# A change to a kernel

A Trainium2 kernel in raw Bass. Each change is traced through the code before it is run; then its result is given, and at the end why.

## The inputs

From the reference program:

~~~python
kernel_name = 'mk_macaron_d1_jaxref_r4_e87e2b'
~~~

The reference program's inputs, by name, type and shape:

~~~text
L0_attn_x: float32 [16, 512, 256]
L0_attn_Wq: float32 [256, 1024]
L0_attn_bq: float32 [1024]
L0_attn_Wkv: float32 [256, 2048]
L0_attn_bkv: float32 [2048]
L0_attn_Wo: float32 [1024, 256]
L0_attn_bo: float32 [256]
L0_ffn_slot_query: float32 [1, 16, 256]
L0_ffn_d_Wq: float32 [256, 256]
L0_ffn_d_Wk: float32 [256, 256]
L0_ffn_d_Wv: float32 [256, 256]
L0_ffn_d_Wo: float32 [256, 256]
L0_ffn_d_bq: float32 [256]
L0_ffn_d_bk: float32 [256]
L0_ffn_d_bv: float32 [256]
L0_ffn_d_bo: float32 [256]
L0_ffn_c_Wq: float32 [256, 256]
L0_ffn_c_Wk: float32 [256, 256]
L0_ffn_c_Wv: float32 [256, 256]
L0_ffn_c_Wo: float32 [256, 256]
L0_ffn_c_bq: float32 [256]
L0_ffn_c_bk: float32 [256]
L0_ffn_c_bv: float32 [256]
L0_ffn_c_bo: float32 [256]
L0_ffn_e_ln_g: float32 [16, 256]
L0_ffn_e_ln_b: float32 [16, 256]
L0_ffn_e_W1: float32 [16, 256, 1024]
L0_ffn_e_b1: float32 [16, 1024]
L0_ffn_e_Wg: float32 [16, 256, 1024]
L0_ffn_e_bg: float32 [16, 1024]
L0_ffn_e_W2: float32 [16, 1024, 256]
L0_ffn_e_b2: float32 [16, 256]
~~~

## The kernel

This version passes the check below. Parts that the changes do not touch are left out, as marked.

~~~python
from contextlib import ExitStack
import numpy as np
import concourse.bass as bass
from concourse import mybir
F32 = mybir.dt.float32
F32R = mybir.dt.float32r
BF16 = mybir.dt.bfloat16
ALU = mybir.AluOpType
ACT = mybir.ActivationFunctionType
AX = mybir.AxisListType
P = 128
B, S, D = 16, 512, 256
TT = S // P
DC = D // P
FH, FDH = 16, 16
NS = 16
HS = FH * NS
HPC = P // FDH
NE, F = 16, 1024
FK = F // P
AH, ADH = 16, 64
AW = AH * ADH
PAIRS = AH // 2
QUAD = 32
# ... lines 25 to 27 left out
    def __init__(self, sem, per, credit=0):
        self.sem, self.per, self.credit = sem, per, credit
    def at(self, j, n):
        assert n + self.credit >= 1 or not isinstance(j, int) or j * self.per + n + self.credit >= 1
        return j * self.per + (n + self.credit)
# ... lines 33 to 35 left out
def bcast(ap, axis, n):
    shape = list(ap.shape)
    return ap.unsqueeze(axis).broadcast_to(shape[:axis] + [n] + shape[axis:])
# ... lines 39 to 44 left out
        sb = lambda n, sh: s.enter_context(nc.sbuf_tensor(n, sh, F32))
        wq, wkT = sb("su_wq", [P, DC, D]), sb("su_wkT", [P, DC, D])
        sqT, bq, bk = sb("su_sqT", [P, DC, NS]), sb("su_bq", [P, DC]), sb("su_bk", [P, DC])
# ... lines 48 to 117 left out
    body(0, first=True)
# ... lines 119 to 123 left out
    for w, src, bias, bsrc, at in ((ring.w1, io["e_W1"], ring.b1, io["e_b1"], w_in[0]), (ring.wg, io["e_Wg"], ring.bg, io["e_bg"], w_in[1])):
# ... lines 125 to 128 left out
def dispatch_phase(nc, io, g, sem, f, x_dram, at_all, ring, w_in):
# ... lines 130 to 133 left out
    NB = 4
# ... lines 135 to 137 left out
    score_mm, max_s, bias_s, exp_s, recip_s, p_s = (
        c("score_mm", DC, DC), c("max", DC), c("bias", DC), c("exp", DC, DC), c("recip", 1), c("p", DC))
    pt_mm, pt_s, at_mm, at_s = c("pt_mm", 2, 4), c("pt", 2, 2), c("at_mm", 1, NB), c("at", 1, 2)
    with ExitStack() as s:
        sb = lambda nm, sh: s.enter_context(nc.sbuf_tensor(name(nm), sh, F32))
        pb = lambda nm, sh: s.enter_context(nc.psum_tensor(name(nm), sh, F32))
        xin, xn = sb("b_x", [P, 2, TT, D]), sb("b_xn", [P, NB, TT, D])
# ... lines 145 to 147 left out
        nmax, ebias, sums, rinv = (sb(x, [P, DC]) for x in ("b_nmax", "b_ebias", "b_sums", "b_rinv"))
        prob, probT = sb("b_prob", [P, 2, DC, S]), sb("b_probT", [P, TT, HS])
        ps_xt, ps_s = pb("ps_xt", [P, DC, S]), pb("ps_s", [P, DC, S])
        ps_pt, ps_at = pb("ps_pt", [P, TT, HS]), pb("ps_at", [P, 2, DC, HS])
# ... lines 152 to 227 left out
            def transpose_x(v):
                pe.wait_ge(xn_s.sem, xn_s.at(v.u, TT))
                pe.wait_ge(xt_s.sem, xt_s.at(v.u, 0))
                for c in range(DC):
                    for i in range(TT):
                        last = nc.tensor.transpose(ps_xt[:, c, i * P:(i + 1) * P],
                                                   xn[:, v.i, i, c * P:(c + 1) * P], g.ident[:])
                    last.then_inc(xt_mm.sem, 1)
            def scores(v):
                pe.wait_ge(xt_s.sem, xt_s.at(v.u, DC))
                pe.wait_ge(exp_s.sem, exp_s.at(v.u, 0))
                for m in range(DC):
                    for c in range(DC):
                        last = nc.tensor.matmul(ps_s[:, m, :], g.G[:, c, m * P:(m + 1) * P], xnT[:, c, :],
                                                start=(c == 0), stop=(c == DC - 1))
                    last.then_inc(score_mm.sem, 1)
# ... lines 244 to 283 left out
            def exps(v, m):
                act.wait_ge(pt_mm.sem, pt_mm.at(v.u, -2))
                act.wait_ge(bias_s.sem, bias_s.at(v.u, m + 1))
                nc.scalar.activation(prob[:, v.par, m, :], ps_s[:, m, :], ACT.Exp, bias=ebias[:, m:m + 1],
                                     accum_out=sums[:, m:m + 1]).then_inc(exp_s.sem, 1)
# ... lines 289 to 308 left out
    one = lambda x: sem(n(x))
    c = lambda x, per: Count(sem(n(x)), per)
    NP = NE // 2
    R = 2 * QUAD
    tab_in, padded, rows_s, v_mm, v_s, o_mm, o_s = (one(x) for x in ("tab", "pad", "rows", "v_mm", "v", "o_mm", "o"))
# ... lines 314 to 316 left out
    ugT_mm, ugT_s, y_mm, y_s, yT_mm, on_s = c("ugT_mm", 1), c("ugT", 1), c("y_mm", 1), c("y", 1), c("yT_mm", 1), c("on", 1)
    kv_mm, kv_s, bk_s = one("kv_mm"), one("kv"), one("bk")
    with ExitStack() as s:
        sb = lambda nm, sh: s.enter_context(nc.sbuf_tensor(name(nm), sh, F32))
        pb = lambda nm, sh: s.enter_context(nc.psum_tensor(name(nm), sh, F32))
        sq, bo = sb("t_sq", [P, 2, D]), sb("t_bo", [P, D])
        gT, bT, b2T = (sb(x, [P, DC, NE]) for x in ("t_gT", "t_bT", "t_b2T"))
        cwk, cwv = sb("t_cwk", [P, DC, D]), sb("t_cwv", [P, DC, D])
        bk, bv, bk4 = sb("t_bk", [P, DC]), sb("t_bv", [P, DC]), sb("t_bk4", [P, DC])
# ... lines 326 to 330 left out
        oT, onT = sb("t_oT", [P, DC, NE, B]), sb("t_onT", [P, DC, NE, B])
# ... lines 332 to 542 left out
def combine_phase(nc, io, g, sem, f, x_dram, out_dram, kT, vT):
# ... lines 544 to 546 left out
    W, NB = 2, 4
    NK = 2 * B // NB
    tab_in, half_s = sem(n("tab")), sem(n("half"))
# ... lines 550 to 553 left out
    xt_mm, xt_s, s_mm, s1_s, o_mm, pt_s = (c(x, 1, 1) for x in ("xt_mm", "xt", "s_mm", "s1", "o_mm", "pt"))
    nm_s, nmr_s = c("nm", 1), c("nmr", 1)
    max_s, sub_s, exp_s, sum_s, rec_s, p_s, xb_s = (c(x, 1) for x in ("max", "sub", "exp", "sum", "rec", "p", "xb"))
    pt_mm, o_s = c("pt_mm", 1, 2), c("o", 1, NB)
# ... lines 558 to 561 left out
    with ExitStack() as s:
        sb = lambda nm, sh: s.enter_context(nc.sbuf_tensor(name(nm), sh, F32))
        pb = lambda nm, sh: s.enter_context(nc.psum_tensor(name(nm), sh, F32))
        bq, bo, boh = sb("t_bq", [P, DC, P]), sb("t_bo", [P, W, D]), sb("t_boh", [P, W, D])
        xin, xb, xo = sb("b_x", [P, NB, W, D]), sb("b_xb", [P, NB, W, D]), sb("b_xo", [P, 2, W, D])
# ... lines 567 to 571 left out
        s1, prob = sb("b_s1", [P, W, HS]), sb("b_prob", [P, 2, W, HS])
# ... lines 573 to 575 left out
        ps_s, ps_pt, ps_o = pb("ps_s", [P, W, HS]), pb("ps_pt", [P, DC, W * P]), pb("ps_o", [P, 2, W, D])
# ... lines 577 to 579 left out
        def _(sp):
# ... lines 581 to 608 left out
        def _(dve):
# ... lines 610 to 633 left out
            def result(v):
                dve.wait_ge(o_mm.sem, o_mm.at(v.u, 1))
                dve.wait_ge(xb_s.sem, xb_s.at(v.u, 1))
                dve.wait_ge(out_s[v.p].sem, out_s[v.p].at(v.j, 0))
                nc.vector.scalar_tensor_tensor(xo[:, v.p], ps_o[:, v.p], 0.5, xb[:, v.i], ALU.mult, ALU.add)\
                    .then_inc(o_s.sem, 1)
# ... lines 640 to 655 left out
        def _(pool):
            pool.wait_ge(half_s, 1)
            def blocks(v):
# ... lines 659 to 681 left out
        def _(pe):
# ... lines 683 to 705 left out
            def transpose_x(v):
                pe.wait_ge(xn_s.sem, xn_s.at(v.u, W))
                pe.wait_ge(xt_s.sem, xt_s.at(v.u, 0))
                for ch in range(DC):
                    for i in range(W):
                        last = nc.tensor.transpose(ps_xt[:, ch, i * P:(i + 1) * P], xn[:, i, ch * P:(ch + 1) * P], g.ident[:])
                last.then_inc(xt_mm.sem, 1)
            def scores(v):
                pe.wait_ge(xt_s.sem, xt_s.at(v.u, 1))
                pe.wait_ge(g_s.sem, g_s.at(v.j, 1))
                pe.wait_ge(s1_s.sem, s1_s.at(v.u, 0))
                for i in range(W):
                    for ch in range(DC):
                        last = nc.tensor.matmul(ps_s[:, i, :], xnT[:, ch, i * P:(i + 1) * P], G[:, v.jp, ch, :],
                                                start=(ch == 0), stop=(ch == DC - 1))
                last.then_inc(s_mm.sem, 1)
# ... lines 722 to 762 left out
        def _(act):
# ... lines 764 to 774 left out
            def values(v):
                act.wait_ge(gu_mm.sem, gu_mm.at(v.j, 2))
                nc.scalar.copy(U[:, v.jp], ps_u[:]).then_inc(g_s.sem, 1)
# ... lines 778 to 784 left out
            def exps(v):
                act.wait_ge(sub_s.sem, sub_s.at(v.u, 1))
                act.wait_ge(pt_mm.sem, pt_mm.at(v.u, -1))
                nc.scalar.activation(prob[:, v.p], s1[:], ACT.Exp).then_inc(exp_s.sem, 1)
            def copy_p(v):
                act.wait_ge(pt_mm.sem, pt_mm.at(v.u, 1))
                act.wait_ge(o_mm.sem, o_mm.at(v.u, 0))
                nc.scalar.copy(pT[:], ps_pt[:]).then_inc(pt_s.sem, 1)
            def body(k, first=False, last=False):
                for i in range(NB):
# ... lines 795 to 803 left out
                    else:
# ... lines 805 to 809 left out
                        exps(unit(k, i))
# ... lines 811 to 818 left out
def attention_phase(nc, io, g, sem, x_dram, out_dram, ffn_sems):
    NP = PAIRS
    WIDTH = [S - kb * P for kb in range(TT)]
    OFF = {}
    TURNS = (None, ((0, 1), (0, 3)), ((0, 2), (1, 2)), ((1, 1), (1, 3)), ((0, 0),), ((1, 0),))
    at = 0
    for turn in TURNS[1:]:
        for hk in turn:
# ... lines 827 to 845 stand in the diff
    PLACE = [slice(o, o + (qt + 1) * P) for qt, o in enumerate((0, 128, 384, 768))]
    def need(eng, cnt, j, value):
        if isinstance(j, int) and j * cnt.per + value + cnt.credit <= 0:
            return
        eng.wait_ge(cnt.sem, cnt.at(j, value))
    def need_held(eng, cnt, j, value):
        if isinstance(j, int) and j * cnt.per + value + cnt.credit <= 0:
            return
        hold(g, eng, cnt.sem, cnt.at(j, value))
    class Slot:
        def __init__(self, j, p, first, last):
            self.j, self.p, self.first, self.last = j, p, first, last
# ... lines 858 to 865 stand in the diff
                slot(Slot(j, p, False, False))
            for p in range(LEAD):
                slot(Slot(j + 1, p, False, False))
        for p in range(LEAD, NP + LEAD):
            slot(Slot(B - 1, p, False, True))
    with ExitStack() as s:
        sb = lambda nm, sh, dt=F32: s.enter_context(nc.sbuf_tensor(n(nm), sh, dt))
        pb = lambda nm, sh: s.enter_context(nc.psum_tensor(n(nm), sh, F32))
        w_parts = {w: [sb(f"w{w}_{x}", [P, 2048], F32R) for x in ("hi", "lo")] for w in ("q", "k", "v", "o")}
# ... lines 875 to 897 stand in the diff
        block = s.enter_context(nc.Block())
        def products(ps, lhs, rhs):
            terms = [(a, b, ch) for a, b in ((0, 0), (0, 1), (1, 0)) for ch in range(len(lhs[0]))]
            for i, (a, b, ch) in enumerate(terms):
                last = nc.tensor.matmul(ps, lhs[a][ch], rhs[b][ch], start=(i == 0), stop=(i == len(terms) - 1))
            return last
        @block.sync
        def _(sp):
            tiles = lambda dram, j: dram[j].rearrange("(i p) d -> p i d", p=P)
            sp.dma_start(xin[:], tiles(x_dram, 0)).then_inc(x_in.sem, 16)
            def weights(i, w):
                sp.dma_start(w_stage[i].rearrange("p (c n) -> p c n", c=PAIRS if w == "o" else DC),
                             io["a_W" + w].rearrange("(c p) n -> p c n", p=P)).then_inc(w_in[i], 16)
# ... lines 911 to 941 stand in the diff
                if p == NP + OUT0 - 1:
                    need_held(sp, xo_s, j, NP)
                    sp.dma_start(tiles(out_dram, j), xout[:]).then_inc(out_s.sem, 16)
            program(sp, slot)
            sp.wait_ge(out_s.sem, out_s.at(B - 1, 16))
# ... lines 947 to 962 stand in the diff
                nc.gpsimd.tensor_tensor(xres[:, i, :], xres[:, i, :], bo[:], ALU.add).then_inc(xb_s.sem, 1)
# ... lines 964 to 978 stand in the diff
            dve.sem_inc(xo_s.sem, 1)
            def weight_low(i):
                dve.wait_ge(w_hi, i + 1)
                hi, lo = w_parts["qkvo"[i]]
                nc.vector.tensor_tensor(lo[:], w_stage[i], hi[:].bitcast(F32), ALU.subtract).then_inc(w_lo, 1)
            def moments(j):
                dve.wait_ge(x_in.sem, x_in.at(j, 16))
                layernorm_stats(nc, g, dve, xin, stats, mv, TT, stats_s, mom_s, j)
            def normalise(j):
                dve.wait_ge(rstd_s.sem, rstd_s.at(j, 1))
                for i in range(TT):
                    nc.vector.tensor_scalar(xin[:, i, :], xin[:, i, :], mv[:, i, 0:1], rstd[:, i:i + 1],
                                            ALU.subtract, ALU.mult).then_inc(xn_s.sem, 1)
# ... lines 992 to 1006 stand in the diff
                dve.wait_ge(wo_mm.sem, wo_mm.at(j, w + 1))
                if grp % 4 == 0:
                    dve.wait_ge(xb_s.sem, xb_s.at(j, TT * (w // NP + 1)))
# ... lines 1010 to 1044 stand in the diff
                nc.vector.tensor_tensor(oT[1][:, at[0], at[1], :], on[:], oT[0][:, at[0], at[1], :].bitcast(F32), ALU.subtract)\
# ... lines 1046 to 1083 stand in the diff
            normalise(0)
            dve.wait_ge(tab_in, 16 * 7)
            nc.vector.tensor_scalar(bqs[:], bq[:], ADH ** -0.5, None, ALU.mult).then_inc(bqs_s, 1)
# ... lines 1087 to 1092 stand in the diff
            act.sem_inc(out_s.sem, 16)
            def weight_high(i):
                act.wait_ge(w_in[i], 16)
                nc.scalar.copy(w_parts["qkvo"[i]][0][:], w_stage[i]).then_inc(w_hi, 1)
# ... lines 1097 to 1168 stand in the diff
            for i in range(2, 4):
                weight_high(i)
            act.wait_ge(bqs_s, 1)
            program(act, slot)
        @block.tensor
# ... lines 1174 to 1303 stand in the diff
    def __init__(self, sb):
        self.w1, self.wg = sb("w1", [P, 2, 2, DC, F]), sb("wg", [P, 2, 2, DC, F])
        self.w2 = sb("w2", [P, 2, 2, FK, D])
# ... lines 1307 to 1309 left out
def macaron_block(nc, io):
    sems = ExitStack()
    with sems, ExitStack() as s:
# ... lines 1313 to 1317 left out
        sb = lambda nm, sh: s.enter_context(nc.sbuf_tensor("sh_" + nm, sh, F32))
        g = Shared()
        g.ident, g.blkmask = sb("ident", [P, P]), sb("blkmask", [P, P])
        g.mhalf = sb("mhalf", [P, TT])
        g.G, g.cb = sb("G", [P, DC, HS]), sb("cb", [P, DC])
        g.wv_pad, g.bv_pad = sb("wv_pad", [P, DC, FH, QUAD]), sb("bv_pad", [P, 4])
        g.wo_pad = sb("wo_pad", [P, 4, D])
# ... lines 1325 to 1329 left out
        with nc.Block() as block:
            @block.gpsimd
            def _(pool):
# ... lines 1333 to 1335 left out
        def ffn(f, src, dst):
            with ExitStack() as t:
                kT = t.enter_context(nc.sbuf_tensor(f"ffn{f}_kT", [P, DC, NS, B], F32))
                vT = t.enter_context(nc.sbuf_tensor(f"ffn{f}_vT", [P, DC, NS, B], F32))
                with ExitStack() as u:
                    at_all = u.enter_context(nc.sbuf_tensor(f"ffn{f}_at", [P, DC, HS, B], F32))
                    ring = ExpertRing(lambda n, sh: u.enter_context(nc.sbuf_tensor(f"ffn{f}_{n}", sh, F32)))
                    w_in = [[sem(f"ex_{w}_in{i}") for i in range(2)] for w in ("w1", "wg", "w2")]
# ... lines 1344 to 1350 left out
def _rotary_order():
    half = ADH // 2
    return np.concatenate([np.arange(0, 16), half + np.arange(0, 16), np.arange(16, 32), half + np.arange(16, 32)])
def _rotary_tables():
    inv = (np.float32(1.0) / np.float32(10000.0) ** (np.arange(0, ADH, 2, dtype=np.float32) / np.float32(ADH))).astype(np.float32)
# ... lines 1356 to 1358 left out
    cos, sin = np.cos(ang)[:, freq].T, np.sin(ang)[:, freq].T * sign[:, None]
    return (np.ascontiguousarray(np.tile(t, (2, 1)).astype(np.float32)) for t in (cos, sin))
def kernel(**inputs):
# ... lines 1362 to 1365 left out
    cols = lambda v: np.ascontiguousarray(v.reshape(-1, P).T)
    rows = lambda v: np.ascontiguousarray(np.broadcast_to(v, (P,) + v.shape))
    byexp = lambda v: np.ascontiguousarray(v.reshape(NE, DC, P).transpose(2, 1, 0))
    pairs = lambda v: np.ascontiguousarray(np.broadcast_to(v[:, None, :], (NE, QUAD, F)).reshape(NE // 2, 2 * QUAD, F))
    order = _rotary_order()
    perm = lambda v: np.ascontiguousarray(v.reshape(-1, AH, ADH)[:, :, order].reshape(v.shape))
    cos, sin = _rotary_tables()
    bv_pad = np.zeros((4, 4, QUAD), np.float32)
    bv_pad[:, :, :FDH] = a["d_bv"].reshape(4, 4, FDH)
    wk, wv = a["a_Wkv"][:, :AW], a["a_Wkv"][:, AW:]
# ... lines 1376 to 1395 left out
    io = {k: nc.dram_tensor("in_" + k, v.shape, mybir.dt.from_np(v.dtype), kind="ExternalInput").ap() for k, v in arrays.items()}
# ... lines 1397 to 1400 left out
~~~

## The check

Each version is built for the chip and then run in the instruction-level simulator with its race detector on. The run must end, and the outputs must be finite and agree with the reference within bounds. A version can fail by a data race, a semaphore race, a deadlock, NaN or inf, wrong values, a read of memory that it has not written, or a refusal by the build. The simulator fills memory that was never written with NaN and refuses most reads of bytes that still belong to an earlier tile.

## Change 1, to the kernel above

~~~diff
--- before.py
+++ after.py
@@ -827,19 +827,20 @@
             OFF[hk] = at
             at += WIDTH[hk[1]]
     FULL = sum(WIDTH)
-    X_LOAD, X_STATS, X_TURN, XRES, OUT0, LEAD = 4, 5, 6, 1, 4, 4
+    X_LOAD, X_TURN, XRES, OUT0, LEAD = 4, 5, 1, 4, 4
+    UNITS = (((3, 0),), ((2, 0),), ((1, 0), (0, 2 * P)))
     n = lambda x: f"att_{x}"
     c = lambda x, per, credit=0: Count(sem(n(x)), per, credit)
     one = lambda x: sem(n(x))
-    tab_in, w_hi, w_lo, bqs_s = (one(x) for x in ("tab", "w_hi", "w_lo", "bqs"))
+    tab_in, w_hi, w_lo, bqs_s, bo_mm, bo_s = (one(x) for x in ("tab", "w_hi", "w_lo", "bqs", "bo_mm", "bo"))
     w_in = [one(f"w{w}_in") for w in "qkvo"]
     x_in, xres_in, out_s = c("x_in", 16), c("xres_in", 16), c("out", 16, 16)
     stats_s, mom_s, veps_s, rstd_s, xn_s = c("stats", TT), c("moments", TT), c("veps", 1), c("rstd", 1), c("xn", TT)
     xt_mm, xhi_s, xlo_s = c("xt_mm", DC), c("xhi", DC), c("xlo", DC)
-    z_mm, z_s, swap_s, sin_s, sum_s, hi_s, lo_s = (
-        [c(f"{x}_{w}", per * NP) for w in "qk"]
-        for x, per in (("z_mm", 1), ("z", 1), ("swap", 128), ("sin", 1), ("sum", 1), ("hi", 1), ("lo", 1)))
-    s_mm, mask_s, max_s, exp_s, rec_s = c("s_mm", 4 * NP), c("mask", 4 * NP), c("max", 4 * NP), c("exp", 8 * NP), c("rec", NP)
+    z_mm, z_s, sin_s, sum_s, hi_s, lo_s = ([c(f"{x}_{w}", NP) for w in "qk"] for x in ("z_mm", "z", "sin", "sum", "hi", "lo"))
+    swap_s = [c(f"swap{i}", 64 * NP) for i in range(2)]
+    s_mm, mask_s, max_s, exp_s = c("s_mm", 3 * NP), c("mask", 3 * NP), c("max", 4 * NP), c("exp", 8 * NP)
+    inv_s, rec_s = c("inv", NP), c("rec", NP)
     pt_mm, pta_s, ptv_s, pv_mm = c("pt_mm", 6 * NP), c("pta", 4 * NP), c("ptv", 2 * NP), c("pv_mm", NP)
     on_s, ohi_s, olo_s = c("on", NP), c("ohi", NP), c("olo", NP)
     v_mm, v_s, wo_mm, xb_s, xo_s = c("v_mm", NP), c("v", NP), c("wo_mm", NP, 1), c("xb", TT), c("xo", NP, 1)
@@ -858,8 +859,16 @@
             self.at = p % NP
         def has(self, q):
             return (q >= 0 or not self.first) and (q < NP or not self.last)
+        def values(self):
+            if self.at == X_TURN:
+                return [u for u in (self.p + 1, self.p + 2) if self.has(u)]
+            if self.at == X_TURN + 1:
+                return []
+            return [self.p + 1] if self.has(self.p + 1) else []
+        def output(self):
+            return self.p >= OUT0 or not self.first
     def program(eng, slot):
-        for p in range(-1, LEAD):
+        for p in range(-2, LEAD):
             slot(Slot(0, p, True, False))
         with eng.Fori(0, B - 1) as j:
             for p in range(LEAD, NP):
@@ -875,23 +884,28 @@
         split = lambda w: [t[:].rearrange("p (c n) -> p c n", c=(PAIRS if w == "o" else DC)) for t in w_parts[w]]
         wq, wk, wv, wo = (split(w) for w in ("q", "k", "v", "o"))
         cos, sin = sb("cos", [P, S]), sb("sin", [P, S])
-        bq, bqs, bk = sb("bq", [P, PAIRS]), sb("bqs", [P, PAIRS]), sb("bk", [P, PAIRS])
-        bv, bo = sb("bv", [P, AW]), sb("bo", [P, D])
+        bq, bqs, bk, bvc = (sb(x, [P, PAIRS]) for x in ("bq", "bqs", "bk", "bvc"))
+        bo = sb("bo", [P, D])
         masked = sb("masked", [P, P], BF16)
         xin, xres, acc, xout = (sb(x, [P, TT, D]) for x in ("x", "xres", "acc", "xout"))
         stats, mv, veps, rstd = sb("st", [P, TT, 6]), sb("mv", [P, TT, 2]), sb("ve", [P, TT]), sb("rs", [P, TT])
         xT = [sb(f"xT_{x}", [P, DC, S], F32R) for x in ("hi", "lo")]
         v = sb("v_sb", [P, 2, TT, 2 * P])
-        z, zs = sb("z_sb", [P, 2, S]), sb("zs", [P, 2, S])
+        z, zs = sb("z_sb", [P, 2, 2, S]), sb("zs", [P, 2, 2, S])
         qk = [[sb(f"{w}T_{x}", [P, 2, S], F32R) for x in ("hi", "lo")] for w in "qk"]
         prob = sb("prob", [P, 2, 2, FULL])
-        nmax, sums, rinv = sb("nmax", [P, 2, TT, 2]), sb("sums", [P, 2, TT, 2]), sb("rinv", [P, TT, 2, ADH])
+        nmax, sums = sb("nmax", [P, 2, TT, 2]), sb("sums", [P, 2, TT, 2])
+        rsum, rinv = sb("rsum", [P, TT, 2]), sb("rinv", [P, TT, 2, ADH])
         probT = sb("probT", [P, 2 * FULL])
         R, on = sb("R", [P, 2, S]), sb("on", [P, S])
         oT = [sb(f"oT_{x}", [P, 2, 2, S], F32R) for x in ("hi", "lo")]
         ps_s = [pb(f"ps_s{i}", [P, 2, S]) for i in range(2)]
         ps_z = [pb(f"ps_z{i}", [P, S]) for i in range(2)]
-        ps_pt, ps_pv = pb("ps_pt", [P, S]), pb("ps_pv", [P, S])
+        ps_p = [pb(f"ps_p{i}", [P, S]) for i in range(2)]
+        turn_bank = lambda p, k: ps_p[(p + k) % 2]
+        mix_bank = lambda p: ps_p[p % 2]
+        v_bank = lambda u: ps_z[1 if u % NP == X_TURN + 2 else 0]
+        out_bank = lambda w: ps_z[0 if (w + OUT0) % NP == X_TURN else 1]
         flat = prob[:].rearrange("p a h n -> p (a h n)")
         w_stage = [flat[:, 0:2048], flat[:, 2048:4096], v[:].rearrange("p a t n -> p (a t n)"), probT[:, 0:2048]]
         of_head = lambda hh: slice(hh * ADH, (hh + 1) * ADH)
@@ -911,31 +925,29 @@
             for i, w in enumerate("qk"):
                 weights(i, w)
             for dst, src in ((bq[:], io["a_bq"]), (bk[:], io["a_bk"]), (cos[:], io["cos"]), (sin[:], io["sin"]),
-                             (masked[:], io["masked"]), (bv[:], io["a_bv"]), (bo[:], io["a_bo"])):
+                             (masked[:], io["masked"]), (bo[:], io["a_bo"])):
                 sp.dma_start(dst, src).then_inc(tab_in, 16)
+            sp.dma_start(bvc[:], io["a_bv"][0].rearrange("(q p) -> p q", p=P), allow_slow_non_contiguous=True).then_inc(tab_in, 16)
             for i, w in enumerate("vo"):
                 weights(2 + i, w)
             for h in ffn_sems:
                 sp.sem_clear(h)
-            def swap(j, p, i):
-                need_held(sp, z_s[i], j, p + 1)
+            def swap(j, u):
+                for part in z_s:
+                    need_held(sp, part, j, u + 1)
                 for at in range(0, P, 32):
                     for a, b in ((at, at + 16), (at + 16, at)):
-                        sp.dma_start(zs[a:a + 16, i, :], z[b:b + 16, i, :]).then_inc(swap_s[i].sem, 16)
+                        sp.dma_start(zs[a:a + 16, u % 2], z[b:b + 16, u % 2]).then_inc(swap_s[u % 2].sem, 16)
             def slot(t):
                 j, p = t.j, t.p
-                if t.at == NP - 1 and t.has(p + 1):
-                    swap(j, p + 1, 0)
-                if t.has(p + 1):
-                    swap(j, p + 1, 1)
-                if t.at != X_TURN and t.has(p + 2):
-                    swap(j, p + 2, 0)
                 if p == XRES:
                     need_held(sp, xo_s, j, 2 - NP)
                     sp.dma_start(xres[:], tiles(x_dram, j)).then_inc(xres_in.sem, 16)
                 if p == X_LOAD and not t.last:
                     need_held(sp, xt_mm, j, DC)
                     sp.dma_start(xin[:], tiles(x_dram, j + 1)).then_inc(x_in.sem, 16)
+                if t.has(p + 2):
+                    swap(j, p + 2)
                 if p == OUT0 - 1 and not t.first:
                     need_held(sp, xo_s, j, 0)
                     sp.dma_start(tiles(out_dram, j - 1), xout[:]).then_inc(out_s.sem, 16)
@@ -947,16 +959,18 @@
         @block.gpsimd
         def _(pool):
             pool.wait_ge(tab_in, 16 * 7)
-            def rotate(j, p, i):
-                pool.wait_ge(swap_s[i].sem, swap_s[i].at(j, 128 * (p + 1)))
-                nc.gpsimd.tensor_tensor(z[:, i, :], z[:, i, :], cos[:], ALU.mult)
-                nc.gpsimd.tensor_tensor(zs[:, i, :], zs[:, i, :], sin[:], ALU.mult).then_inc(sin_s[i].sem, 1)
-                pool.wait_ge(sin_s[i].sem, sin_s[i].at(j, p + 1))
-                nc.gpsimd.tensor_tensor(z[:, i, :], z[:, i, :], zs[:, i, :], ALU.add).then_inc(sum_s[i].sem, 1)
-            def key_low(j, p):
-                pool.wait_ge(hi_s[1].sem, hi_s[1].at(j, p + 1))
+            def rotate(j, u, i):
+                m = u % 2
+                if i == 1:
+                    pool.wait_ge(swap_s[m].sem, swap_s[m].at(j, 128 * (u // 2 + 1)))
+                nc.gpsimd.tensor_tensor(z[:, m, i, :], z[:, m, i, :], cos[:], ALU.mult)
+                nc.gpsimd.tensor_tensor(zs[:, m, i, :], zs[:, m, i, :], sin[:], ALU.mult).then_inc(sin_s[i].sem, 1)
+                pool.wait_ge(sin_s[i].sem, sin_s[i].at(j, u + 1))
+                nc.gpsimd.tensor_tensor(z[:, m, i, :], z[:, m, i, :], zs[:, m, i, :], ALU.add).then_inc(sum_s[i].sem, 1)
+            def key_low(j, u):
+                pool.wait_ge(hi_s[1].sem, hi_s[1].at(j, u + 1))
                 hi, lo = qk[1]
-                nc.gpsimd.tensor_tensor(lo[:, p % 2, :], z[:, 1, :], hi[:, p % 2, :].bitcast(F32), ALU.subtract)\
+                nc.gpsimd.tensor_tensor(lo[:, u % 2, :], z[:, u % 2, 1, :], hi[:, u % 2, :].bitcast(F32), ALU.subtract)\
                     .then_inc(lo_s[1].sem, 1)
             def residual(j, i):
                 pool.wait_ge(xres_in.sem, xres_in.at(j, 16))
@@ -964,15 +978,16 @@
             def slot(t):
                 j, p = t.j, t.p
                 if t.has(p + 1):
+                    rotate(j, p + 1, 1)
                     rotate(j, p + 1, 0)
-                    rotate(j, p + 1, 1)
                     key_low(j, p + 1)
                 if p in (XRES + 1, XRES + 2):
                     for i in range(2):
                         residual(j, 2 * (p - XRES - 1) + i)
-                if p == X_STATS and not t.last:
+                if p == X_LOAD and not t.last:
                     layernorm_rstd(nc, g, pool, mv, veps, rstd, TT, mom_s, veps_s, rstd_s, j + 1)
             layernorm_rstd(nc, g, pool, mv, veps, rstd, TT, mom_s, veps_s, rstd_s, 0)
+            pool.wait_ge(bo_s, 1)
             program(pool, slot)
         @block.vector
         def _(dve):
@@ -992,15 +1007,8 @@
             def x_low(j):
                 for ch in range(DC):
                     dve.wait_ge(xhi_s.sem, xhi_s.at(j, ch + 1))
-                    nc.vector.tensor_tensor(xT[1][:, ch, :], ps_z[ch][:], xT[0][:, ch, :].bitcast(F32), ALU.subtract)\
+                    nc.vector.tensor_tensor(xT[1][:, ch, :], ps_z[1 - ch][:], xT[0][:, ch, :].bitcast(F32), ALU.subtract)\
                         .then_inc(xlo_s.sem, 1)
-            def values(j, u):
-                ch, half = u // 2, u % 2
-                need(dve, pv_mm, j, 2 * (ch - 2) + 2)
-                dve.wait_ge(v_mm.sem, v_mm.at(j, u + 1))
-                cols = slice((ch % 4) * 2 * P, (ch % 4 + 1) * 2 * P)
-                nc.vector.tensor_tensor(v[:, ch % 2, 2 * half:2 * half + 2, :], ps_z[1][:].rearrange("p (t n) -> p t n", t=2),
-                                        bcast(bv[:, cols], 1, 2), ALU.add).then_inc(v_s.sem, 1)
             def result(j, w):
                 grp, half = w // 2, w % 2
                 t = slice(2 * half, 2 * half + 2)
@@ -1010,35 +1018,37 @@
                 if grp % 4 == 3:
                     dve.wait_ge(out_s.sem, out_s.at(j, 16 * (w // NP)))
                 dst, src = (xout if grp % 4 == 3 else acc), (xres if grp % 4 == 0 else acc)
-                nc.vector.tensor_tensor(dst[:, t, :], ps_z[1][:].rearrange("p (t d) -> p t d", t=2), src[:, t, :], ALU.add)\
+                nc.vector.tensor_tensor(dst[:, t, :], out_bank(w)[:].rearrange("p (t d) -> p t d", t=2), src[:, t, :], ALU.add)\
                     .then_inc(xo_s.sem, 1)
-            def query_low(j, p):
-                dve.wait_ge(hi_s[0].sem, hi_s[0].at(j, p + 1))
+            def query_low(j, u):
+                dve.wait_ge(hi_s[0].sem, hi_s[0].at(j, u + 1))
                 hi, lo = qk[0]
-                nc.vector.tensor_tensor(lo[:, p % 2, :], z[:, 0, :], hi[:, p % 2, :].bitcast(F32), ALU.subtract)\
+                nc.vector.tensor_tensor(lo[:, u % 2, :], z[:, u % 2, 0, :], hi[:, u % 2, :].bitcast(F32), ALU.subtract)\
                     .then_inc(lo_s[0].sem, 1)
             def largest(j, p, i):
-                qt, ps = TT - 1 - i, ps_s[i % 2]
-                diagonal = ps[:, :, qt * P:(qt + 1) * P]
-                dve.wait_ge(s_mm.sem, s_mm.at(j, 4 * p + i + 1))
-                nc.vector.tensor_tensor(diagonal, diagonal, bcast(masked[:], 1, 2), ALU.add).then_inc(mask_s.sem, 1)
-                dve.wait_ge(mask_s.sem, mask_s.at(j, 4 * p + i + 1))
-                nc.vector.tensor_reduce(nmax[:, p % 2, qt, :], ps[:, :, 0:(qt + 1) * P], AX.X, ALU.max, negate=True)\
-                    .then_inc(max_s.sem, 1)
+                ps, tiles = ps_s[(3 * p + i) % 2], UNITS[i]
+                (qt, at), blocks = tiles[0], len(tiles)
+                diagonal = ps[:, :, at + qt * P:at + (qt + blocks) * P].rearrange("p h (b k) -> p h b k", k=P)
+                dve.wait_ge(s_mm.sem, s_mm.at(j, 3 * p + i + 1))
+                nc.vector.tensor_tensor(diagonal, diagonal, bcast(bcast(masked[:], 1, blocks), 1, 2), ALU.add).then_inc(mask_s.sem, 1)
+                dve.wait_ge(mask_s.sem, mask_s.at(j, 3 * p + i + 1))
+                for qt, at in tiles:
+                    nc.vector.tensor_reduce(nmax[:, p % 2, qt, :], ps[:, :, at:at + (qt + 1) * P], AX.X, ALU.max, negate=True)\
+                        .then_inc(max_s.sem, 1)
             def reciprocals(j, p):
                 dve.wait_ge(exp_s.sem, exp_s.at(j, 8 * p + 8))
-                need(dve, pt_mm, j, 6 * (p - 1) + 1)
-                nc.vector.reciprocal(rinv[:], bcast(sums[:, p % 2], 3, ADH)).then_inc(rec_s.sem, 1)
+                need(dve, rec_s, j, p)
+                nc.vector.reciprocal(rsum[:], sums[:, p % 2]).then_inc(inv_s.sem, 1)
             def copy_pt(j, p, k):
                 need(dve, pv_mm, j, p)
                 dve.wait_ge(pt_mm.sem, pt_mm.at(j, 6 * p + k + 1))
                 a = OFF[TURNS[k][0]]
-                nc.vector.tensor_copy(probT[:, a:a + S], ps_pt[:]).then_inc(ptv_s.sem, 1)
+                nc.vector.tensor_copy(probT[:, a:a + S], turn_bank(p, k)[:]).then_inc(ptv_s.sem, 1)
             def divide(j, p):
                 dve.wait_ge(pv_mm.sem, pv_mm.at(j, p + 1))
                 dve.wait_ge(pta_s.sem, pta_s.at(j, 4 * p + 1))
                 need(dve, ohi_s, j, p)
-                nc.vector.tensor_tensor(on[:], ps_pv[:], R[:, p % 2, :], ALU.mult).then_inc(on_s.sem, 1)
+                nc.vector.tensor_tensor(on[:], mix_bank(p)[:], R[:, p % 2, :], ALU.mult).then_inc(on_s.sem, 1)
             def low_part(j, p):
                 dve.wait_ge(ohi_s.sem, ohi_s.at(j, p + 1))
                 at = (p // 2) % 2, p % 2
@@ -1046,38 +1056,31 @@
                     .then_inc(olo_s.sem, 1)
             def slot(t):
                 j, p = t.j, t.p
+                if t.has(p):
+                    largest(j, p, 0)
                 if t.has(p - 1):
                     reciprocals(j, p - 1)
                 if t.has(p):
-                    largest(j, p, 0)
+                    largest(j, p, 1)
+                if t.has(p - 2):
+                    divide(j, p - 2)
+                if p == X_TURN + 1 and not t.last:
+                    x_low(j + 1)
                 if p == X_TURN and not t.last:
                     normalise(j + 1)
-                if t.has(p - 2):
-                    divide(j, p - 2)
-                if t.has(p):
-                    largest(j, p, 1)
-                if t.at != NP - 1 and t.has(p + 1):
-                    query_low(j, p + 1)
                 if t.has(p - 2):
                     low_part(j, p - 2)
                 if t.has(p - 1):
                     copy_pt(j, p - 1, 1)
+                    copy_pt(j, p - 1, 3)
                 if t.has(p):
                     largest(j, p, 2)
-                if t.at == NP - 1 and t.has(p + 1):
+                if t.has(p + 1):
                     query_low(j, p + 1)
-                if t.has(p + 1):
-                    values(j, p + 1)
-                if p == X_STATS and not t.last:
+                if t.output():
+                    result(j, p - OUT0)
+                if p == X_LOAD and not t.last:
                     moments(j + 1)
-                if t.has(p - 1):
-                    copy_pt(j, p - 1, 3)
-                if p >= OUT0 or not t.first:
-                    result(j, p - OUT0)
-                if t.has(p):
-                    largest(j, p, 3)
-                if p == X_TURN and not t.last:
-                    x_low(j + 1)
             moments(0)
             for i in range(2):
                 weight_low(i)
@@ -1087,6 +1090,8 @@
             x_low(0)
             for i in range(2, 4):
                 weight_low(i)
+            dve.wait_ge(bo_mm, 1)
+            nc.vector.tensor_tensor(bo[:], ps_p[0][:, 0:D], bo[:], ALU.add).then_inc(bo_s, 1)
             program(dve, slot)
         @block.scalar
         def _(act):
@@ -1097,72 +1102,83 @@
             def x_high(j):
                 for ch in range(DC):
                     act.wait_ge(xt_mm.sem, xt_mm.at(j, ch + 1))
-                    nc.scalar.copy(xT[0][:, ch, :], ps_z[ch][:]).then_inc(xhi_s.sem, 1)
-            def evacuate(j, p, i):
-                act.wait_ge(z_mm[i].sem, z_mm[i].at(j, p + 1))
-                need(act, lo_s[i], j, p)
-                at = p % NP
-                nc.scalar.activation(z[:, i, :], ps_z[0][:], ACT.Identity, bias=(bqs, bk)[i][:, at:at + 1],
+                    nc.scalar.copy(xT[0][:, ch, :], ps_z[1 - ch][:]).then_inc(xhi_s.sem, 1)
+            def evacuate(j, u, i):
+                act.wait_ge(z_mm[i].sem, z_mm[i].at(j, u + 1))
+                need(act, lo_s[i], j, u - 1)
+                at = u % NP
+                nc.scalar.activation(z[:, u % 2, i, :], ps_z[i][:], ACT.Identity, bias=(bqs, bk)[i][:, at:at + 1],
                                      scale=(ADH ** -0.5, 1.0)[i]).then_inc(z_s[i].sem, 1)
-            def high(j, p, i):
-                act.wait_ge(sum_s[i].sem, sum_s[i].at(j, p + 1))
-                need(act, s_mm, j, 4 * (p - 1))
-                nc.scalar.copy(qk[i][0][:, p % 2, :], z[:, i, :]).then_inc(hi_s[i].sem, 1)
-            def exps(j, p, i):
-                qt = TT - 1 - i
+            def high(j, u, i):
+                act.wait_ge(sum_s[i].sem, sum_s[i].at(j, u + 1))
+                need(act, s_mm, j, 3 * (u - 1))
+                nc.scalar.copy(qk[i][0][:, u % 2, :], z[:, u % 2, i, :]).then_inc(hi_s[i].sem, 1)
+            def exps(j, p, qt):
+                i = min(TT - 1 - qt, 2)
+                ps, at = ps_s[(3 * p + i) % 2], dict(UNITS[i])[qt]
                 need(act, pt_mm, j, 6 * (p - 1))
-                act.wait_ge(max_s.sem, max_s.at(j, 4 * p + i + 1))
+                act.wait_ge(max_s.sem, max_s.at(j, 4 * p + TT - qt))
                 for hh in range(2):
-                    nc.scalar.activation(prob[:, p % 2, hh, PLACE[qt]], ps_s[i % 2][:, hh, 0:(qt + 1) * P], ACT.Exp,
+                    nc.scalar.activation(prob[:, p % 2, hh, PLACE[qt]], ps[:, hh, at:at + (qt + 1) * P], ACT.Exp,
                                          bias=nmax[:, p % 2, qt, hh:hh + 1],
                                          accum_out=sums[:, p % 2, qt, hh:hh + 1]).then_inc(exp_s.sem, 1)
+            def spread(j, p):
+                act.wait_ge(inv_s.sem, inv_s.at(j, p + 1))
+                need(act, pt_mm, j, 6 * (p - 1) + 1)
+                nc.scalar.copy(rinv[:], bcast(rsum[:], 3, ADH)).then_inc(rec_s.sem, 1)
+            def values(j, u):
+                ck, half = u // 2, u % 2
+                act.wait_ge(v_mm.sem, v_mm.at(j, u + 1))
+                need(act, pv_mm, j, 2 * (ck - 2) + 2)
+                nc.scalar.copy(v[:, ck % 2, 2 * half:2 * half + 2, :], v_bank(u)[:].rearrange("p (t n) -> p t n", t=2))\
+                    .then_inc(v_s.sem, 1)
             def copy_r(j, p):
                 need(act, on_s, j, p - 1)
                 act.wait_ge(pt_mm.sem, pt_mm.at(j, 6 * p + 1))
-                nc.scalar.copy(R[:, p % 2, :], ps_pt[:]).then_inc(pta_s.sem, 1)
+                nc.scalar.copy(R[:, p % 2, :], turn_bank(p, 0)[:]).then_inc(pta_s.sem, 1)
             def copy_pt(j, p, k):
                 need(act, pv_mm, j, p)
                 act.wait_ge(pt_mm.sem, pt_mm.at(j, 6 * p + k + 1))
                 a = OFF[TURNS[k][0]]
-                nc.scalar.copy(probT[:, a:a + S], ps_pt[:]).then_inc(pta_s.sem, 1)
+                nc.scalar.copy(probT[:, a:a + S], turn_bank(p, k)[:]).then_inc(pta_s.sem, 1)
             def high_part(j, p):
                 act.wait_ge(on_s.sem, on_s.at(j, p + 1))
                 need(act, wo_mm, j, 2 * (p // 2) - 2)
                 nc.scalar.copy(oT[0][:, (p // 2) % 2, p % 2, :], on[:]).then_inc(ohi_s.sem, 1)
             def slot(t):
                 j, p = t.j, t.p
-                if t.at == NP - 1 and t.has(p + 1):
-                    evacuate(j, p + 1, 0)
-                if t.has(p + 1):
-                    evacuate(j, p + 1, 1)
+                if p == X_TURN + 1 and not t.last:
+                    x_high(j + 1)
                 if t.has(p):
-                    exps(j, p, 0)
-                if t.at != NP - 1 and t.has(p + 1):
-                    high(j, p + 1, 0)
+                    exps(j, p, 3)
+                if t.has(p - 1):
+                    spread(j, p - 1)
+                if t.has(p):
+                    exps(j, p, 2)
                 if t.has(p - 2):
                     high_part(j, p - 2)
+                if t.has(p + 2):
+                    evacuate(j, p + 2, 0)
                 if t.has(p - 1):
                     copy_r(j, p - 1)
-                if t.has(p):
-                    exps(j, p, 1)
-                if t.at == NP - 1 and t.has(p + 1):
-                    high(j, p + 1, 0)
-                if t.at != X_TURN and t.has(p + 2):
-                    evacuate(j, p + 2, 0)
-                if t.has(p):
-                    exps(j, p, 2)
-                if t.has(p - 1):
-                    copy_pt(j, p - 1, 2)
+                if t.has(p + 2):
+                    evacuate(j, p + 2, 1)
                 if t.has(p + 1):
                     high(j, p + 1, 1)
                 if t.has(p - 1):
+                    copy_pt(j, p - 1, 2)
+                for u in t.values():
+                    values(j, u)
+                if t.has(p + 1):
+                    high(j, p + 1, 0)
+                if t.has(p):
+                    exps(j, p, 1)
+                if t.has(p - 1):
                     copy_pt(j, p - 1, 4)
                 if t.has(p):
-                    exps(j, p, 3)
+                    exps(j, p, 0)
                 if t.has(p - 1):
                     copy_pt(j, p - 1, 5)
-                if p == X_TURN and not t.last:
-                    x_high(j + 1)
             for i in range(2):
                 weight_high(i)
             x_high(0)
@@ -1174,130 +1190,148 @@
         def _(pe):
             pe.sem_inc(wo_mm.sem, 1)
             pe.wait_ge(tab_in, 16 * 7)
-            def transpose_x(j):
+            def transpose_x(j, first=False):
                 pe.wait_ge(xn_s.sem, xn_s.at(j, TT))
-                need(pe, z_s[1], j, 0)
-                need(pe, xo_s, j, X_TURN - OUT0 + 1 - NP)
                 for ch in range(DC):
+                    if not first:
+                        cnt, value = ((v_s, 0), (xo_s, X_TURN - OUT0 + 1 - NP))[ch]
+                        pe.wait_ge(cnt.sem, cnt.at(j, value))
                     for i in range(TT):
-                        last = nc.tensor.transpose(ps_z[ch][:, i * P:(i + 1) * P], xin[:, i, ch * P:(ch + 1) * P], g.ident[:])
+                        last = nc.tensor.transpose(ps_z[1 - ch][:, i * P:(i + 1) * P], xin[:, i, ch * P:(ch + 1) * P], g.ident[:])
                     last.then_inc(xt_mm.sem, 1)
-            def project(j, p, i):
-                at = p % NP
-                if i == 1:
-                    need(pe, z_s[0], j, p + 1)
-                elif at == 0:
-                    pe.wait_ge(xlo_s.sem, xlo_s.at(j, DC * (p // NP + 1)))
+            def output_bias():
+                pe.wait_ge(w_in[3], 16)
+                raw = w_stage[3].rearrange("p (c n) -> p c n", c=PAIRS)
+                for q in range(PAIRS):
+                    last = nc.tensor.matmul(ps_p[0][:, 0:D], bvc[:, q:q + 1].broadcast_to([P, P]), raw[:, q, :],
+                                            start=(q == 0), stop=(q == PAIRS - 1))
+                last.then_inc(bo_mm, 1)
+            def project(t, u, i):
+                j, at = t.j, u % NP
+                if at == 0:
+                    pe.wait_ge(xlo_s.sem, xlo_s.at(j, DC * (u // NP + 1)))
+                elif i == 0:
+                    if at == 1:
+                        need(pe, z_s[0], j, u)
+                    else:
+                        need(pe, v_s, j, u - 1)
                 else:
-                    need(pe, z_s[1], j, p)
+                    need(pe, xo_s, j, u - 2 - OUT0)
+                    if t.first:
+                        need(pe, z_s[1], j, u)
                 w = (wq, wk)[i]
-                products(ps_z[0][:], [[part[:, ch, at * P:(at + 1) * P] for ch in range(DC)] for part in w],
+                products(ps_z[i][:], [[part[:, ch, at * P:(at + 1) * P] for ch in range(DC)] for part in w],
                          [[part[:, ch, :] for ch in range(DC)] for part in xT]).then_inc(z_mm[i].sem, 1)
-            def values(j, u):
-                ck, half = u // 2, u % 2
-                if u % NP == 0:
-                    pe.wait_ge(xlo_s.sem, xlo_s.at(j, DC * (u // NP + 1)))
-                else:
-                    need(pe, xo_s, j, u - 1 - OUT0)
+            def values(t, u, half):
+                ck, side, second = u // 2, u % 2, v_bank(u) is ps_z[1]
+                if half == 0:
+                    part = z_s[1 if second else 0]
+                    pe.wait_ge(part.sem, part.at(t.j, u + (1 if second else 2) if t.has(u + 1) else u + 1))
                 cols = slice((ck % 4) * 2 * P, (ck % 4 + 1) * 2 * P)
-                for k in range(2):
-                    at = slice((2 * half + k) * P, (2 * half + k + 1) * P)
-                    out = products(ps_z[1][:, k * 2 * P:(k + 1) * 2 * P], [[part[:, ch, at] for ch in range(DC)] for part in xT],
-                                   [[part[:, ch, cols] for ch in range(DC)] for part in wv])
-                out.then_inc(v_mm.sem, 1)
+                at = slice((2 * side + half) * P, (2 * side + half + 1) * P)
+                out = products(v_bank(u)[:, half * 2 * P:(half + 1) * 2 * P], [[part[:, ch, at] for ch in range(DC)] for part in xT],
+                               [[part[:, ch, cols] for ch in range(DC)] for part in wv])
+                if half == 1:
+                    out.then_inc(v_mm.sem, 1)
             def scores(j, p, i):
-                qt, ps = TT - 1 - i, ps_s[i % 2]
+                ps = ps_s[(3 * p + i) % 2]
                 if i == 0:
                     for part in lo_s:
                         pe.wait_ge(part.sem, part.at(j, p + 1))
-                need(pe, exp_s, j, 8 * p + 2 * i - 2)
-                wide = max((qt + 1) * P, 2 * P)
+                need(pe, exp_s, j, 8 * p + (-4, 0, 2)[i])
                 q, k = qk
-                for m, (a, b) in enumerate(((0, 0), (0, 1), (1, 0))):
-                    for hh in range(2):
-                        last = nc.tensor.matmul(ps[:, hh, 0:wide], q[a][of_head(hh), p % 2, qt * P:(qt + 1) * P],
-                                                k[b][of_head(hh), p % 2, 0:wide], start=(m == 0), stop=(m == 2))
+                for qt, at in UNITS[i]:
+                    wide = max((qt + 1) * P, 2 * P)
+                    for m, (a, b) in enumerate(((0, 0), (0, 1), (1, 0))):
+                        for hh in range(2):
+                            last = nc.tensor.matmul(ps[:, hh, at:at + wide], q[a][of_head(hh), p % 2, qt * P:(qt + 1) * P],
+                                                    k[b][of_head(hh), p % 2, 0:wide], start=(m == 0), stop=(m == 2))
                 last.then_inc(s_mm.sem, 1)
             def spread_sums(j, p):
                 pe.wait_ge(rec_s.sem, rec_s.at(j, p + 1))
-                need(pe, pta_s, j, 4 * p)
                 for qt in range(TT):
-                    last = nc.tensor.transpose(ps_pt[:, qt * P:(qt + 1) * P], rinv[:, qt].rearrange("p h e -> p (h e)"), g.ident[:])
+                    last = nc.tensor.transpose(turn_bank(p, 0)[:, qt * P:(qt + 1) * P], rinv[:, qt].rearrange("p h e -> p (h e)"), g.ident[:])
                 last.then_inc(pt_mm.sem, 1)
             def transposes(j, p, k):
                 if k == 1:
-                    pe.wait_ge(exp_s.sem, exp_s.at(j, 8 * p + 8))
-                if k in (2, 4):
-                    pe.wait_ge(ptv_s.sem, ptv_s.at(j, 2 * p + k // 2))
+                    need(pe, on_s, j, p)
+                elif k in (2, 4):
+                    pe.wait_ge(pta_s.sem, pta_s.at(j, 4 * p + k // 2))
                 else:
-                    pe.wait_ge(pta_s.sem, pta_s.at(j, 4 * p + (k + 1) // 2))
+                    pe.wait_ge(ptv_s.sem, ptv_s.at(j, 2 * p + (k - 1) // 2))
                 at = 0
                 for hh, kb in TURNS[k]:
                     for qt in range(kb, TT):
-                        last = nc.tensor.transpose(ps_pt[:, at:at + P], prob[:, p % 2, hh, PLACE[qt]][:, kb * P:(kb + 1) * P], g.ident[:])
+                        last = nc.tensor.transpose(turn_bank(p, k)[:, at:at + P], prob[:, p % 2, hh, PLACE[qt]][:, kb * P:(kb + 1) * P], g.ident[:])
                         at += P
                 last.then_inc(pt_mm.sem, 1)
             def mix(j, p):
                 pe.wait_ge(pta_s.sem, pta_s.at(j, 4 * p + 4))
                 pe.wait_ge(ptv_s.sem, ptv_s.at(j, 2 * p + 2))
                 pe.wait_ge(v_s.sem, v_s.at(j, 2 * (p // 2) + 2))
-                need(pe, on_s, j, p)
                 for kb in range(TT):
                     for hh in range(2):
                         col = (p % 2) * P + hh * ADH
-                        last = nc.tensor.matmul(ps_pv[of_head(hh), kb * P:S], v[:, (p // 2) % 2, kb, col:col + ADH],
+                        last = nc.tensor.matmul(mix_bank(p)[of_head(hh), kb * P:S], v[:, (p // 2) % 2, kb, col:col + ADH],
                                                 probT[:, OFF[hh, kb]:OFF[hh, kb] + WIDTH[kb]], start=(kb == 0), stop=(kb == TT - 1))
                 last.then_inc(pv_mm.sem, 1)
-            def output(j, w, values_before):
+            def output(t, w, k):
                 grp, half = w // 2, w % 2
-                pe.wait_ge(olo_s.sem, olo_s.at(j, 2 * grp + 2))
-                if values_before:
-                    pe.wait_ge(v_s.sem, v_s.at(j, w + OUT0 + 2))
-                else:
-                    pe.wait_ge(xo_s.sem, xo_s.at(j, w))
-                for k in range(2):
-                    at = slice((2 * half + k) * P, (2 * half + k + 1) * P)
-                    pairs = [(2 * grp + m) % NP for m in range(2)]
-                    out = products(ps_z[1][:, k * D:(k + 1) * D], [[part[:, grp % 2, m, at] for m in range(2)] for part in oT],
-                                   [[part[:, q, :] for q in pairs] for part in wo])
-                out.then_inc(wo_mm.sem, 1)
+                if k == 0:
+                    pe.wait_ge(olo_s.sem, olo_s.at(t.j, 2 * grp + 2))
+                    if t.at == X_TURN or t.last and t.p == X_TURN + 1:
+                        pe.wait_ge(v_s.sem, v_s.at(t.j, t.p + 2))
+                    elif t.last and t.p > X_TURN + 1:
+                        pe.wait_ge(xo_s.sem, xo_s.at(t.j, w))
+                    else:
+                        pe.wait_ge(z_s[1].sem, z_s[1].at(t.j, t.p + 3))
+                at = slice((2 * half + k) * P, (2 * half + k + 1) * P)
+                pairs = [(2 * grp + m) % NP for m in range(2)]
+                out = products(out_bank(w)[:, k * D:(k + 1) * D], [[part[:, grp % 2, m, at] for m in range(2)] for part in oT],
+                               [[part[:, q, :] for q in pairs] for part in wo])
+                if k == 1:
+                    out.then_inc(wo_mm.sem, 1)
             def slot(t):
                 j, p = t.j, t.p
+                first_value, turned, out = t.values()[0:1], t.has(p - 1), t.output()
                 if t.has(p):
                     scores(j, p, 0)
-                if t.at == NP - 1 and t.has(p + 1):
-                    project(j, p + 1, 0)
-                if t.has(p + 1):
-                    project(j, p + 1, 1)
+                    scores(j, p, 1)
                 if t.has(p - 2):
                     mix(j, p - 2)
-                if t.has(p):
-                    scores(j, p, 1)
-                if t.has(p - 1):
+                if t.has(p + 2):
+                    project(t, p + 2, 0)
+                if turned:
                     spread_sums(j, p - 1)
-                if t.at != X_TURN and t.has(p + 2):
-                    project(j, p + 2, 0)
-                if t.has(p - 1):
+                if t.has(p + 2):
+                    project(t, p + 2, 1)
+                if turned:
                     transposes(j, p - 1, 1)
+                for u in first_value:
+                    values(t, u, 0)
+                if turned:
+                    transposes(j, p - 1, 2)
+                for u in first_value:
+                    values(t, u, 1)
+                if turned:
+                    transposes(j, p - 1, 3)
+                for u in t.values()[1:]:
+                    for half in range(2):
+                        values(t, u, half)
                 if t.has(p):
                     scores(j, p, 2)
-                if t.has(p + 1):
-                    values(j, p + 1)
-                if t.has(p - 1):
-                    transposes(j, p - 1, 2)
-                if p >= OUT0 or not t.first:
-                    output(j, p - OUT0, t.has(p + 1))
-                if t.has(p - 1):
-                    transposes(j, p - 1, 3)
-                if t.has(p):
-                    scores(j, p, 3)
-                if t.has(p - 1):
+                if out:
+                    output(t, p - OUT0, 0)
+                if turned:
                     transposes(j, p - 1, 4)
+                if out:
+                    output(t, p - OUT0, 1)
+                if turned:
+                    transposes(j, p - 1, 5)
                 if p == X_TURN and not t.last:
                     transpose_x(j + 1)
-                if t.has(p - 1):
-                    transposes(j, p - 1, 5)
-            transpose_x(0)
+            transpose_x(0, first=True)
+            output_bias()
             pe.wait_ge(w_lo, 4)
             program(pe, slot)
 class ExpertRing:
~~~

### Trace

1. Hunks in order.
- Constants: X_STATS goes, X_TURN becomes 5, `UNITS` gives three score units per pair, and the semaphores are re-dimensioned. `swap_s` goes per parity with 64·NP.
- `values()` and `output()` are added; the prologue starts at p = -2.
- Buffers: `z`/`zs` gain a parity axis; `bv` becomes `bvc`; `rsum` is new; `ps_pt`/`ps_pv` become `ps_p[2]` with bank-choosing lambdas.
- SP: `bvc` load, one combined swap per unit.
- Pool: rotate by parity, rstd at slot 4, wait on `bo_s`.
- DVE: `largest` over units, `rsum`, new order, `bo` add.
- ACT: `values` and `spread` arrive, new order.
- PE: new waits, `output_bias`, split values/output, new order.

2. Swap counts. Each unit issues 8 DMAs of 16, so 128, with four units per parity per j: 512 = 64·NP. Unit 8 gives 128·5 = 640, which is the next j's 128. Can unit u overwrite `zs` while u-2 is read? `swap` needs `z_s` u+1, and `evacuate` needs `lo_s` u-1, so u-2 is finished. The same chain keeps two in-flight units off one swap semaphore.

3. Table count: six loop loads (bq, bk, cos, sin, masked, bo) plus `bvc` make 7, matching `16 * 7`. `bvc[p,q] = bv[128q+p]` matches `raw[:, q, :]`, whose rows are Wo's 128q+p. Softmax rows sum to one, so bv·Wo may be added once to `bo`. `bo_s` gates Pool's residual. `raw` is probT; its first copy waits on `pt_mm`, which PE increments after this.

4. `ps_z` hand-offs.
- Slot -1: project 1 waits for both z_s of unit 0; values 0 waits `z_s[0]` = 2.
- Slot 0: project 2 on bank 0 needs `v_s` 1; on bank 1 `xo_s` is skipped and `t.first` supplies `z_s[1]` 2.
- Slot 4: output waits `z_s[1]` 7, the evacuation of unit 6.
- Slot 5: values 6 (bank 0) waits `z_s[0]` 8; values 7 (bank 1) waits `z_s[1]` 8; output w=1 in bank 0 waits `v_s` 7. Then the x transpose writes bank 1 after `v_s` 8 and bank 0 after `xo_s` 8j+3, which is result w=1 with the credit.
- Slot 6: project 8 waits for both `xlo`; output waits `z_s[1]` 9.
- Slot 7: project 9 waits `z_s[0]` 9 and `xo_s` for w=2.
- Last j, slot 6 uses `v_s` 8, then slots 7 to 11 use `xo_s` w. No gap appears.

5. `ps_p` in slot p. Mix(p-2) takes bank p%2 and spread(p-1) the other. Turn 1 takes p%2 after `on_s` of p-2. Turns 2 and 4 follow `pta` 1 and 2; turns 3 and 5 follow `ptv` 1 and 2. `spread_sums` lost its `pta_s` wait, but the preceding mix waited for `pta_s` 4(p-2)+4. At p=1 there is no mix, and the bank's only earlier use was the bias sum, read by DVE before `inv_s`. Turn 1 lost its `exp_s` wait; `rec_s` follows `inv_s`, which followed exp 8p+8.

6. Small operands. `spread` on ACT waits `pt_mm` 6(p-1)+1 before rewriting `rinv`; `reciprocals` waits `rec_s` p before rewriting `rsum`. `prob`, `probT`, `R` and `v` keep their release waits. For u=8, `pv_mm` 6 is mix(5), issued earlier in slot 7.

7. Deadlock, middle slot. PE scores 0 and 1 need slot p-1 work; DVE then masks; ACT exps 3, spread, exps 2, high part, evacuations. PE's value half 0 needs evacuation 0, which ACT reaches before copy_r. Turn 3 needs DVE copy 1, which follows turn 1. Scores 2 needs exp 8p+2. `query_low` needs `high` 0, which ACT issues before exps 1. In slot 6 project 8 needs `x_low`; DVE reaches it after divide(4), whose mix precedes the project on PE. No cycle.

8. Score banks. `ps_s[i]` is 4 KiB per partition, so each hh is one bank. Bank reuse: unit g waits for g-2, giving exp counts 8p-4, 8p and 8p+2, all right. Unit 2 puts qt=1 in columns 0 to 255 and qt=0 in 256 to 511 of the same banks. The second start clears bits, not data, after qt=1 has had all three matmuls, so the values hold. The diagonal slice 128:384 splits into qt=1's block and qt=0's block, as the mask needs.

9. Who else touches those two banks at that time? DVE runs two reductions, each with `.then_inc(max_s.sem, 1)`. For qt=1 the count is 4p+3, for qt=0 it is 4p+4. ACT's `exps(j, p, 1)` waits `max_s.at(j, 4 * p + TT - qt)` = 4p+3. It then reads `ps[:, hh, 0:256]` in banks hh=0 and hh=1. The reduction for qt=0 reads `ps[:, :, 256:384]` of the same two banks, all 128 partitions, after that very increment.

10. Does anything order the two? ACT's earlier waits in the slot (`sum_s`, `v_mm`, `pt_mm` among them) do not involve the second reduction, and DVE waits for no `exp_s` between the reductions. So ACT read and DVE read of one bank × quadrant are unordered. The Trainium skill's PSUM page states that ScalarE-read with VectorE-read on one bank × quadrant collides, disjoint columns included, and that readers may get wrong data. The old code gave each score tile one reduction and one increment, so ACT followed the last DVE read; merging two tiles breaks that.

11. Space. PSUM: 4 + 2 + 2 = 8 banks. SBUF grows by 8 KiB for `z`/`zs`, less 4 KiB for `bv`; the printed attention buffers sum to about 187 KiB plus about 11 KiB shared, and the remaining shared lines are left out. `bvc` broadcast as stationary operand is a plain step-0 fp32 read.

12. Weighing: values, counts and waits otherwise close. The one finding is the pair of unordered reads in shared PSUM banks, present in every pair of every batch. Both accesses are reads, so a detector looking only for a write would let it through; that keeps the forecast uncertain. By the stated hardware rule, a bank conflict between ACT and DVE is expected first.

Verdict before the run: it fails with a data race (chance of passing: 45 in 100).

### Result

The version failed with a data race.

~~~text
PsumBankConflict: PSUM bank conflict (core 0): Activation READ(att_ps_s0) and the earlier DVE READ(att_ps_s0) both use PSUM bank 0, partitions 0-31, and nothing orders them: the earlier instruction is DVE instruction #766 and engine Activation is only synchronized with DVE instructions through #765.
Prior Instruction I-4494 : DVE TensorReduce out=[dt.float32@att_nmax_set:[[16, 128], [1, 2]]] in=[dt.float32@att_ps_s0_set+256:[[1024, 128], [512, 2], [1, 128]]] op=AluOpType.max axis=AxisListType.X negate=True  update:S[att_max]++1
Current Instruction I-5254 : ACT Activation wait:S[att_max]>=3 out=[dt.float32@att_prob_set+128:[[5120, 128], [1, 256]], dt.float32@att_sums_set+2:[[16, 128], [1, 1]]] in=[dt.float32@att_ps_s0_set:[[1024, 128], [1, 256]], dt.float32@att_nmax_set+2:[[16, 128], [1, 1]], 1, 0] func=ActivationFunctionType.Exp  update:S[att_exp]++1
~~~

## Trying a fix

Steps 9 and 10 found this fault. The message's DVE TensorReduce on `att_ps_s0` at column 256 is the qt=0 reduction; Activation's `S[att_max]>=3` is the qt=1 wait at p=0. The repair must make that wait 4p+4, which keeps the merged unit.

~~~diff
--- before.py
+++ after.py
@@ -1118,5 +1118,5 @@
                 ps, at = ps_s[(3 * p + i) % 2], dict(UNITS[i])[qt]
                 need(act, pt_mm, j, 6 * (p - 1))
-                act.wait_ge(max_s.sem, max_s.at(j, 4 * p + TT - qt))
+                act.wait_ge(max_s.sem, max_s.at(j, 4 * p + (1, 2, 4)[i]))
                 for hh in range(2):
                     nc.scalar.activation(prob[:, p % 2, hh, PLACE[qt]], ps[:, hh, at:at + (qt + 1) * P], ACT.Exp,
~~~

Both Exp passes over unit 2 now wait for 4p+4, so ACT reads its banks after both reductions. Units 0 and 1 keep 4p+1 and 4p+2. DVE needs no ACT result between the two reductions, so no cycle arises, and no increment or buffer changes. The recounted `ps_z`, `ps_p` and score-bank handoffs close. The remaining risk is a fault elsewhere in this large reordering that the first conflict hid, perhaps beside left-out code. Chance of passing: 80 in 100.

The patched version passed the check.

The run confirms that waiting for 4p+4 removes the conflict and that no further fault shows; the patched version was not run on a chip. The patch cures the fault. A wait for 4p+4 is not the only possible repair, though: any order between ACT's qt=1 reads and DVE's qt=0 reduction would meet the rule; no other one was tried. The patch gives up only the overlap of the qt=1 exponentials with the qt=0 reduction, which was the conflict itself. `UNITS`, the packed banks and every increment stay, and the printed code shows no second place to mend.

## Why change 1 failed

The deciding rule is on the Trainium skill's PSUM page: ScalarE and VectorE must not access one bank × quadrant at the same time, reads included, disjoint columns too.

Before the change only one score tile at a time lay in a pair of banks, so the reduction counted by `4 * p + i + 1` was the last DVE read there before the exponentials. After it the qt=0 reduction also reads the banks of qt=1, and the count 4p+3 does not cover it.

A chip would be harmed whenever the reads overlap: the page reports `PSUM_COLLISION`, status 1004 and wrong data in colliding reads. Not run on a chip.

The trace in hindsight. The forecast was right, by the true cause: steps 9 and 10 decided it, and they hold. The recount agrees on the 512 per swap semaphore, the seven table loads, the exp thresholds 8p-4, 8p and 8p+2, and `xo_s` 8j+3. Step 12's open doubt, whether a detector lets two reads through, is settled: the checker reports read against read. Step 11's space sum rested partly on left-out shared lines; the run got past the build. The patched version's pass agrees with the trace's other findings, as far as the simulator goes.

To carry over. When two tiles are packed into the same PSUM banks and reduced one by one, check that every access of another engine to the same bank and quadrant is ordered before or after each of those reductions, not only after the one whose result it uses. A wait for the last reduction is one way. Read against read counts, in disjoint columns too.
